# A change to a kernel

A Trainium2 kernel in raw Bass. Each change is traced through the code before it is run; then its result is given, and at the end why.

## The inputs

From the reference program:

~~~python
kernel_name = 'mk_gnn_preln_d2_gnn_r8_45eb65'
~~~

The reference program's inputs, by name, type and shape:

~~~text
x: float32 [12500, 64]
src: int32 [200000]
dst: int32 [200000]
edge_attr_64: float32 [200000, 64]
L0_gnn_W1l: float32 [64, 64]
L0_gnn_W1r: float32 [64, 64]
L0_gnn_b1: float32 [64]
L0_gnn_W2l: float32 [64, 64]
L0_gnn_W2r: float32 [64, 64]
L0_gnn_b2: float32 [64]
L1_gnn_W1: float32 [192, 64]
L1_gnn_b1: float32 [64]
L1_gnn_W2: float32 [64, 64]
L1_gnn_b2: float32 [64]
~~~

## The kernel

This version passes the check below. Parts that the changes do not touch are left out, as marked.

~~~python
from contextlib import ExitStack
import concourse.bass as bass
from concourse import mybir
P = 128
N = 12500
E = 200000
D = 64
D1 = D + 1
BT = 30
BE = BT * P
NB = -(-E // BE)
FULL = E // BE
REST = E - FULL * BE
W = P
W_SHIFT = 7
WINDOWS = N // W + 1
ROWS = WINDOWS * W
# ... lines 18 to 20 left out
SW = 2 * W
SW_SHIFT = 8
SRC_WINDOWS = -(-N // SW)
GU = 7
NG = SRC_WINDOWS // GU
SLOTS = SRC_WINDOWS * P
RING_ROWS = SLOTS + BE
NONE = 16384
STEPS = ((0, 2), (2, 4), (4, 6), (6, 7))
FETCHED = 2
ET = 6
ES = BT // ET
# ... lines 33 to 36 left out
CH = 8
ZC = 1264
PT = 10
PIECES = BT // PT
AT = 9
QUAD = 4
# ... lines 43 to 56 stand in the diff
AX = mybir.AxisListType.X
F32 = mybir.dt.float32
BF16 = mybir.dt.bfloat16
# ... lines 60 to 64 left out
class Own:
    def __init__(self, nc, own, name):
        self.nc, self.own, self.name, self.all = nc, own, name, []
    def tmp(self, s, shape, dt=F32):
        return self.own.enter_context(self.nc.sbuf_tensor(f"{self.name}_{s}", shape, dt))
    def psum(self, s, shape, dt=F32):
        return self.own.enter_context(self.nc.psum_tensor(f"{self.name}_{s}", shape, dt))
# ... lines 72 to 83 left out
def wait_alone(eng, sem, value):
    if not isinstance(value, int):
        value = eng.to_reg(value)
    eng.wait_ge(sem, 1)
    eng.wait_ge(sem, value)
# ... lines 89 to 92 left out
def in_rings(eng, count, ring, body, rounds=1):
# ... lines 94 to 113 left out
        part = slice(i * n, (i + 1) * n)
# ... lines 115 to 121 left out
        part = slice(i * n, (i + 1) * n)
# ... lines 123 to 142 left out
    def __init__(self, k, o):
        self.parts = 7
        self.square = k.own
        self.sum, self.var, self.root, self.rough, self.fix = (o.tmp(t, [P, WINDOWS]) for t in ("sum", "var", "root", "rough", "fix"))
        self.step, self.centred, self.squared, self.var_ready, self.root_ready = o.sems("step", "centred", "squared", "var_ready", "root_ready")
def constants(nc, ctx, k):
    def sb(name, shape, dt=F32):
        return ctx.enter_context(nc.sbuf_tensor(name, shape, dt))
    def dram(name, shape, dt=F32):
        return nc.dram_tensor(name, shape, dt).ap()
    def sem(name):
        return ctx.enter_context(nc.semaphore(name))
    k.got_landed = several(NG, sem, "got_landed")
    k.missed_landed = {name: [sem(f"{name}_{what}_landed") for what in ("got", "other", "attr")] for name in ("missed1", "missed2", "missed3")}
    k.ident = sb("ident", [P, P])
# ... lines 158 to 163 left out
    k.node_of = sb("node_of", [P, 2])
# ... lines 165 to 181 left out
    k.parts = sb("parts", [P, WINDOWS, PARTS, D], BF16)
# ... lines 183 to 185 left out
    k.slot_rows = dram("slot_rows", [NB, SLOTS], BF16)
# ... lines 187 to 212 left out
        half = len(tile_groups)
# ... lines 214 to 218 left out
        blocks_made, blocks_stored, offset_landed, row_landed, zeros_stored, w_turned, step, d_rows_made, d_rows_stored = o.sems(
            "blocks_made", "blocks_stored", "offset_landed", "row_landed", "zeros_stored", "w_turned", "step", "d_rows_made", "d_rows_stored")
# ... lines 221 to 379 left out
    def __init__(self, k, rows, index, edge_attr):
        self.k, self.rows, self.index = k, rows, index
        self.attr = edge_attr[0:FULL * BE, :].rearrange("(p t) d -> p t d", t=ET)
        self.loaded, self.tiles = 0, 0
    def load(self, eng, upto):
        while self.loaded < min(upto, EARLY_LAST):
            if self.loaded >= EARLY_BUFS:
                self.wait_chunk(eng, self.loaded - EARLY_BUFS)
            self.load_to(eng, self.loaded, self.rows[self.loaded % EARLY_BUFS])
            self.loaded += 1
    def load_to(self, eng, c, rows):
        at = (ES * FIRST_EARLY + c) * P
# ... lines 392 to 397 left out
        pool.indirect_dma_start(self.k.early_sorted, bass.IndirectOffsetOnAxis(ap=index, axis=0),
                                rows[:, t, :], None).then_inc(self.k.early_scattered[c % EARLY_BUFS], 16)
    def scatter(self, pool, tiles):
        for at in range(self.tiles, min(self.tiles + tiles, EARLY_LAST * ET)):
            self.send(pool, at // ET, at % ET, self.rows[at // ET % EARLY_BUFS], self.index[:, at:at + 1])
            self.tiles = at + 1
# ... lines 404 to 407 left out
    def __init__(self, nc, own, k):
        o = Own(nc, own, "early")
        self.k = k
        self.pairs = [(e, min(e + 2, EARLY)) for e in range(0, EARLY, 2)]
        self.dst_rows = o.tmp("dst_rows", [2 * SRC_WINDOWS, len(self.pairs), P], BF16)
        self.turn_ps = o.psum("turn_ps", [P, 1024], BF16)
        self.index_made, self.turned, self.kept, self.stored = o.sems("index_made", "turned", "kept", "stored")
        own.callback(o.clear)
# ... lines 416 to 448 left out
        staged, turned, h_t_ready, product, kept = o.sems("staged", "turned", "h_t_ready", "product", "kept")
# ... lines 450 to 593 left out
class Sorting:
    def __init__(self, k, o):
        self.k = k
        self.member, self.planes = o.tmp("member", [P, BT, SRC_COLS], BF16), o.tmp("planes", [P, BT, 2, SRC_COLS], BF16)
        self.number = pair(o.tmp, "number", [P, 3, BT, QUAD], BF16)
        self.earlier, self.tile_rows = o.tmp("earlier", [BT, SRC_WINDOWS], BF16), o.tmp("tile_rows", [BT, BT, P], BF16)
        self.ranks = o.tmp("ranks", [P, BT, SRC_WINDOWS], BF16)
        self.rank, self.rank_quads, self.rank_of = o.tmp("rank", [P, BT]), o.tmp("rank_quads", [P, BT, QUAD], BF16), o.tmp("rank_of", [P, NB, BT], BF16)
        self.missed = o.tmp("missed", [P, 1])
        self.hot = o.tmp("slot_hot", [P, BT, P], BF16)
        self.slot_now = o.tmp("slot_now", [P, SRC_WINDOWS], BF16)
        self.row = o.tmp("slot_row", [SRC_WINDOWS, P], BF16)
        self.count_ps, self.rank_ps, self.slot_ps = o.psum("count_ps", [P, 512]), o.psum("rank_ps", [P, 512]), o.psum("slot_ps", [P, 512])
        self.row_ps = o.psum("row_ps", [P, 1024], BF16)
        self.numbered, self.member_made, self.planes_made, self.counted, self.earlier_kept, self.ranked, self.ranks_kept, self.chosen_made = o.sems(
            "numbered", "member_made", "planes_made", "counted", "earlier_kept", "ranked", "ranks_kept", "chosen_made")
        self.rank_taken, self.rank_kept, self.rank_spread, self.hot_made, self.scattered, self.slots_taken, self.row_turned, self.row_made = o.sems(
            "rank_taken", "rank_kept", "rank_spread", "slot_hot_made", "scattered", "slots_taken", "row_turned", "row_made")
        self.tables_made, self.row_stored, self.missed_summed, self.step = o.sems("tables_made", "row_stored", "missed_summed", "sort_step")
# ... lines 613 to 628 left out
        made = dve.tensor_tensor(self.planes[:, :, i, :].rearrange("p t (n q) -> p t n q", q=QUAD), self.member[:].rearrange("p t (n q) -> p t n q", q=QUAD),
                                 wide(self.number[h][:, 1 + i], 2, shape), ALU.mult)
# ... lines 631 to 653 left out
        to = self.rank_ps[:, 0:PT * SRC_WINDOWS].rearrange("p (t w) -> p t w", w=SRC_WINDOWS)
# ... lines 655 to 685 left out
    def scatter(self, pe, c, n, j):
        if j == 0:
            pe.wait_ge(self.planes_made, c + 1)
            if n >= 1:
                pe.wait_ge(self.slots_taken, c)
        pe.wait_ge(self.hot_made, PIECES * c + j + 1)
        to = self.slot_ps[:, 0:2 * SRC_WINDOWS].rearrange("p (i w) -> p i w", i=2)
        for t in range(j * PT, (j + 1) * PT):
            mm = pe.matmul(to, self.hot[:, t, :], self.planes[:, t, :, 0:SRC_WINDOWS], start=(t == 0), stop=(t == BT - 1))
        if j == PIECES - 1:
            mm.then_inc(self.scattered, 1)
# ... lines 697 to 723 left out
        for i, part in enumerate((slice(0, n), slice(n, NB))):
# ... lines 725 to 729 left out
    def count_missed(self, dve):
        flags = self.planes[:].rearrange("p t i w -> p (t i w)")[:, 0:NB * BT]
        dve.wait_ge(self.scattered, NB)
# ... lines 733 to 738 left out
        pe.wait_ge(self.step, 10)
        pe.matmul(self.rank_ps[0:1, 0:1], self.missed[:], self.k.iota[:, 1:2], start=True, stop=True).then_inc(self.missed_summed, 1)
def conv(nc, k, name, sorting):
# ... lines 742 to 748 stand in the diff
        assert all(len(s) == ns for s in steps) and 2 * bs % banks == 0 and bs % bufs == 0
        s = Sorting(k, o) if sorting else None
        home = (0, 1, 2, 0, 1, 2, 1) if sorting else (0, 1, 2, 3, 0, 1, 2)
        hot_t, hot_d = several(max(home) + 1, o.tmp, "hot_t", [P, 2, most], BF16), several(max(home) + 1, o.tmp, "hot_d", [P, GU, SW], BF16)
        lane = home if sorting else tuple(range(NG))
        since, since_row = ([min(n for n in range(1, NG + 1) if of[g - n] == of[g]) for g in range(NG)] for of in (home, lane))
        slot_row = several(max(lane) + 1, o.tmp, "slot_row", [P, most], BF16)
# ... lines 756 to 762 left out
        got, index = [o.tmp(f"got{g}", [P, n, PARTS * D + 2], BF16) for g, n in enumerate(fetched)], pair(o.tmp, "index", [P, NG, FETCHED], U32)
        got_landed, done = k.got_landed, 0 if sorting else NB
# ... lines 765 to 772 left out
        landed = several(NG, o.sem, "landed")
        begun, hot_t_made, hot_d_made, expanded, copied, reduced, summed, dst_ready, moved, added = o.sems(
            "begun", "hot_t_made", "hot_d_made", "expanded", "copied", "reduced", "summed", "dst_ready", "moved", "added")
# ... lines 776 to 799 left out
        def _(sp):
            def load(b, n):
                if sorting:
                    s.store_row(sp, b)
                    sp.wait_ge(s.row_stored, 16 * (b + 1))
                for g in range(NG):
                    if n >= 1 or g >= since_row[g]:
                        sp.wait_ge(hot_t_made, NG * b + g - since_row[g] + 1)
                    n_cols = (GU - fetched[g]) * P
                    sp.dma_start(slot_row[lane[g]][:, 0:n_cols], k.slot_rows[bass.ds(b, 1), g * GU * P:g * GU * P + n_cols].to_broadcast([P, n_cols])).then_inc(landed[g], 16)
            def clear_early(e):
                to = k.early_sorted[bass.ds(RING_ROWS * e, SLOTS), :].rearrange("(p r) d -> p (r d)", p=P)
# ... lines 812 to 815 left out
            if sorting:
# ... lines 817 to 819 left out
                with sp.Fori(1 + EARLY, NB) as b:
                    load(b, MANY)
                sp.wait_ge(zeros_stored, 16 * EARLY)
            else:
                to = k.sorted.rearrange("(p r) d -> p (r d)", p=P)
                pieces = RB * RING_ROWS * D // P // ZC
                for b in range(1, NB):
# ... lines 827 to 834 stand in the diff
            pool.memset(k.acc[:], 0.0).then_inc(begun, 1)
            if sorting:
                pool.tensor_copy(s.tile_rows[:], wide(k.ident_b[0:BT, 0:BT], 2, [BT, BT, P])).then_inc(s.tables_made, 1)
            pool.memset(zero[:], 0.0).then_inc(zero_made, 1)
            def number_rows(b, h, n):
# ... lines 840 to 845 left out
                pool.tensor_copy(index[h][:], row_no[:]).then_inc(index_made, 1)
            def fetch(b, h, n):
# ... lines 848 to 850 left out
                for g in range(NG):
                    if n >= 1:
                        wait_alone(pool, reduced, NG * (b - 1) + g + 1)
                    for f in range(fetched[g]):
                        at = FETCHED - fetched[g] + f
                        pool.indirect_dma_start(got[g][:, f, 0:PARTS * D], None, k.parts_table, bass.IndirectOffsetOnAxis(ap=index[h][:, g, at:at + 1], axis=0)).then_inc(got_landed[g], 16)
# ... lines 857 to 860 left out
            if sorting:
                with pool.Fori(1, NB // 2) as i:
                    for h in range(2):
                        fetch(2 * i + h, h, MANY)
# ... lines 865 to 871 stand in the diff
            def expand(b, h, n, i):
                g, (u0, u1) = i // ns, steps[i // ns][i % ns]
                if i % ns == 0:
                    pe.wait_ge(hot_t_made, NG * b + g + 1)
                if n >= 1 or i >= 2:
                    pe.wait_ge(copied, bs * b + i - 1)
                for u in range(u0, u1):
                    at = (u - u0) * PARTS * D
                    for v in range(2):
                        mm = pe.matmul(rows_ps[(bs * h + i) % banks][:, at:at + PARTS * D], hot_t[home[g]][:, v, u * P:(u + 1) * P],
                                       k.parts[:, 2 * (GU * g + u) + v].rearrange("p i d -> p (i d)"), start=(v == 0), stop=(v == 1))
                mm.then_inc(expanded, 1)
            def reduce(b, h, n, i):
                g, (u0, u1) = i // ns, steps[i // ns][i % ns]
                if i % ns == 0:
                    pe.wait_ge(hot_d_made, NG * b + g + 1)
                if i == 0 and n >= 2:
# ... lines 889 to 895 stand in the diff
                        mm = pe.matmul(sums[h][:, v * wide_cols:(v + 1) * wide_cols], hot_d[home[g]][:, u, v * P:(v + 1) * P], row,
                                       start=(i == 0 and u == 0 and v == 0), stop=(i == bs - 1 and u == GU - 1), skip_group_check=True)
                if i % ns == ns - 1:
                    mm.then_inc(reduced, 1)
            def move(b, n):
                pe.wait_ge(summed, b + 1)
                if n >= 1:
                    pe.wait_ge(added, b)
                to = [moved_ps[:, v * cols:(v + 2) * cols] for v in range(2)]
                of = block_sum[:, :, 0:cols]
                pe.matmul(to[0].rearrange("p (v d) -> p v d", v=2), moved_to[:, 0:P], of, start=True, stop=False, skip_group_check=True)
                pe.matmul(to[1].rearrange("p (v d) -> p v d", v=2), moved_to[:, P:SW], of, start=False, stop=True, skip_group_check=True).then_inc(moved, 1)
# ... lines 908 to 1000 left out
        def _(dve):
# ... lines 1002 to 1079 left out
            in_turn(dve, first, second)
            take(NB - 1, (NB - 1) % 2, MANY)
            add(NB - 1, MANY)
# ... lines 1083 to 1092 stand in the diff
        self.q = j if isinstance(b, int) and b == 0 else ES * b + j - (ES - 1)
        self.times = b if j else b + 1
class Slot:
    def __init__(self, part, next_part, group, turned, number=None):
        self.part, self.next_part, self.turned, self.number = part, next_part, turned, number
        self.ahead, self.now, self.one_back, self.two_back, self.before = (group(d) for d in (1, 0, -1, -2, -NG))
def wait_positive(eng, sem, value):
    if not isinstance(value, int) or value > 0:
        eng.wait_ge(sem, value)
def sum_edges(nc, k, edge_attr):
    with ExitStack() as own:
# ... lines 1104 to 1107 left out
        home, home_of_part = (0, 1, 2, 0, 1, 2, 1), (0, 1, 0, 1, 0)
        since = [min(n for n in range(1, NG + 1) if home[g - n] == home[g]) for g in range(NG)]
        since_part = [min(n for n in range(1, ES + 1) if home_of_part[j - n] == home_of_part[j]) for j in range(ES)]
        b_win, index = several(ES, o.tmp, "b_win", [P, PARTS * D], BF16), several(RB, o.tmp, "index", [P, BT], U32)
        edges, slot_row = several(NG, o.tmp, "edges", [P, GU, D]), several(NG, o.tmp, "slot_row", [P, GU * P], BF16)
        hot_t, hot = several(max(home) + 1, o.tmp, "hot_t", [P, 2, GU * P], BF16), several(max(home) + 1, o.tmp, "hot", [P, GU, SW], BF16)
        parts = several(max(home) + 1, o.tmp, "parts", [P, GU, PARTS, D1], BF16)
        src_of = pair(o.tmp, "src_of", [P, SRC_WINDOWS, QUAD], BF16)
        distance, minus_node, one = o.tmp("distance", [P, GU * P], BF16), o.tmp("minus_node", [P, 1]), o.tmp("one", [P, 1])
# ... lines 1117 to 1120 left out
        attr_ps, rows_ps, nodes_ps = o.psum("attr_ps", [P, QUAD, P]), o.psum("rows_ps", [P, CH, D]), o.psum("nodes_ps", [P, 512])
        nodes = nodes_ps[:, 0:SW // 2]
        a_ps, sums = several(max(home) + 1, o.psum, "a_ps", [P, CH, D]), pair(o.psum, "sums", [P, 512])
        attr_landed, dst_landed, b_landed, scattered = (several(ES, o.sem, s) for s in ("attr_landed", "dst_landed", "b_landed", "scattered"))
        edges_landed, row_landed, early_dst_landed = (several(n, o.sem, s) for n, s in ((NG, "edges_landed"), (NG, "row_landed"), (EARLY_ROWS, "early_dst_landed")))
        turned, attr_ready, hot_b_made, product, rows_ready, index_made = o.sems("turned", "attr_ready", "hot_b_made", "product", "rows_ready", "index_made")
        split, a_first, a_second, src_ready, rest_landed, nodes_kept = o.sems("split", "a_first", "a_second", "src_ready", "rest_landed", "nodes_kept")
        hot_t_made, expanded, totaled, first_made, left_made, second_made, third_made, summed, added = o.sems(
            "hot_t_made", "expanded", "totaled", "first_made", "left_made", "second_made", "third_made", "summed", "added")
        scalars_made, distant, other_made = o.sems("scalars_made", "distant", "other_made")
        early_turned, early_ready, early_used, early_hot_made, early_hot_used, early_b_landed = o.sems(
            "early_turned", "early_ready", "early_used", "early_hot_made", "early_hot_used", "early_b_landed")
# ... lines 1133 to 1174 stand in the diff
            return NB - 1 if isinstance(group.index, int) and group.index == 0 else group.index - 1
        @block.sync
        def _(sp):
            last = edge_attr[FULL * BE:FULL * BE + REST_P * ET, :].rearrange("(p t) d -> p (t d)", t=ET)
            rest = edge_attr[FULL * BE + REST_P * ET:E, :].rearrange("(p t) d -> p (t d)", p=1)
            most = REST_P // 16 * 16
            def load(part):
                b, j = part.b, part.j
                again = not isinstance(b, int) or b >= 2 or b == 1 and j == 0
                at = NB - 1 if isinstance(b, int) and b == 0 else b - 1
                before = Part(b - 1, j, None)
                if again:
                    sp.wait_ge(turned, before.q + 1)
                if isinstance(b, int) and b == 0:
                    sp.dma_start(attr[j][REST_P:REST_P + 1, 0:REST_T * D], rest).then_inc(rest_landed, 16)
                    sp.dma_start(attr[j][most:REST_P, :], last[most:REST_P, :]).then_inc(rest_landed, 16)
                    sp.wait_ge(rest_landed, 32)
                    sp.dma_start(attr[j][0:most, :], last[0:most, :]).then_inc(attr_landed[j], 16)
                else:
                    sp.dma_start(attr[j][:], edge_attr[0:FULL * BE, :].rearrange("(p t) d -> p (t d)", t=ET)[bass.ds((ES * at + j) * P, P), :]).then_inc(attr_landed[j], 16)
                if again:
                    sp.wait_ge(product, before.q + 1)
                least = sp.value_load(k.block_row[0:1, bass.ds(ES * at + (NB + j), 1)], min_val=0, max_val=N)
                sp.dma_start(b_win[j][:], k.b_table[bass.ds(least, P), :]).then_inc(b_landed[j], 16)
                if again:
                    sp.wait_ge(hot_b_made, before.q + 1)
                sp.dma_start(dst_row[j][:], k.dst_rows[bass.ds(at, 1), j * ET * P:(j + 1) * ET * P].to_broadcast([P, ET * P])).then_inc(dst_landed[j], 16)
# ... lines 1202 to 1222 stand in the diff
                if group.early:
# ... lines 1224 to 1235 stand in the diff
            def slot(s):
                if s.number == 1 - NG:
                    for j in range(1, ES):
                        k.early.load_to(sp, EARLY * ES - ES + j, rows[j])
                if s.part is not None:
                    load(s.part)
                if s.now is not None:
                    take(s.now, s.before)
            in_turn(sp, slot)
        @block.gpsimd
        def _(pool):
            def slot(s):
                if s.number == 1 - NG:
                    pool.wait_ge(late_made, 1)
                    for j in range(1, ES):
                        for t in range(ET):
                            k.early.send(pool, EARLY * ES - ES + j, t, rows[j], late_index[:, (j - 1) * ET + t:(j - 1) * ET + t + 1])
                if s.part is None:
                    return
                b, j = s.part.b, s.part.j
# ... lines 1256 to 1263 stand in the diff
                    at = j * ET + t
                    pool.indirect_dma_start(k.sorted, bass.IndirectOffsetOnAxis(ap=index[s.part.ring][0:used, at:at + 1], axis=0), rows[j][0:used, t, :], None).then_inc(scattered[j], 16)
            in_turn(pool, slot)
            k.early.wait_all(pool, EARLY * ES)
            for s in range(ES):
                pool.wait_ge(scattered[s], 16 * ET * Part(NORMAL - 1, s, None).times)
        @block.tensor
        def _(pe):
            pe.sem_inc(expanded, NG)
            pe.sem_inc(summed, 2 * NG)
            def turn(part, now):
                pe.wait_ge(attr_landed[part.j], 16 * part.times)
# ... lines 1276 to 1278 left out
                for i in range(ET // 2):
                    mm = pe.transpose(attr_ps[:, i, :], attr[part.j][:, i * P:(i + 1) * P], k.ident[:])
                mm.then_inc(turned, 1)
            def products(part):
                q, j = part.q, part.j
                to = home_of_part[j]
                pe.wait_ge(attr_ready, q + 1)
                wait_positive(pe, rows_ready, q)
                for i in range(ET // 2):
                    pe.matmul(rows_ps[:, 2 * i:2 * i + 2, :], attr_t[to][:, i, :], k.edge_attr_w[:], start=(i == 0), stop=False, skip_group_check=True)
                pe.wait_ge(hot_b_made, q + 1)
                pe.wait_ge(b_landed[j], 16 * part.times)
                for t in range(ET):
                    for i in range(PARTS):
                        mm = pe.matmul(rows_ps[:, t, :], hot_b[to][:, t * P:(t + 1) * P], b_win[j][:, i * D:(i + 1) * D],
# ... lines 1294 to 1311 stand in the diff
                        units, half = (slice(2 * i, 2 * i + 2), slice(0, 2)) if i < QUAD - 1 else (slice(GU - 1, GU), slice(1, 2))
                        mm = pe.matmul(a_ps[at][:, units, :], early_t[:, i, :], k.edge_attr_w[:, half, :], start=(i == 0), stop=False, skip_group_check=True)
                    mm.then_inc(early_used, 1)
                    if g == 0:
                        pe.wait_ge(early_b_landed, 16 * (group.index + 1))
                    pe.wait_ge(early_hot_made, group.done)
                    for u in range(GU):
                        for v in range(2):
                            for i in range(PARTS):
                                mm = pe.matmul(a_ps[at][:, u, :], early_hot[:, v, u * P:(u + 1) * P], early_b[:, v, i * D:(i + 1) * D], start=False, stop=False, skip_group_check=True)
                    mm.then_inc(early_hot_used, 1)
                for u in range(GU):
                    for v in range(2):
                        for i in range(PARTS):
                            first = v == 0 and i == 0 and not group.early
                            mm = pe.matmul(a_ps[at][:, u, :], hot_t[at][:, v, u * P:(u + 1) * P], k.parts[:, 2 * (GU * g + u) + v, i, :],
# ... lines 1328 to 1343 stand in the diff
                if s.number == -NG:
                    turn(s.part, None)
                if s.next_part is not None:
                    turn(s.next_part, s.now)
                if s.part is not None:
                    products(s.part)
                if s.two_back is not None:
                    sum_up(s.two_back)
                if s.ahead is not None and s.ahead.early:
                    early_turn(s.ahead, s.turned)
                if s.now is not None:
                    expand(s.now)
# ... lines 1356 to 1359 left out
        def _(act):
            def turned_back(part):
                act.wait_ge(turned, part.q + 1)
                wait_positive(act, product, part.q + 1 - since_part[part.j])
                act.copy(attr_t[home_of_part[part.j]][:], attr_ps[:, 0:ET // 2, :]).then_inc(attr_ready, 1)
            def rest(part):
                b, j = part.b, part.j
                act.wait_ge(product, part.q + 1)
                if isinstance(b, int) and b == 1 and j:
                    k.early.wait_chunk(act, EARLY * ES - ES + j)
# ... lines 1370 to 1397 stand in the diff
                wait_positive(act, early_used, group.done - 1)
                act.copy(early_t[:], attr_ps[:]).then_inc(early_ready, 1)
            def split_first(i):
                part = slice(i * GW, (i + 1) * GW)
                act.copy(k.parts[:, part, 0, :], own_a[:, part, :]).then_inc(a_first, 1)
            def split_second(i):
                part = slice(i * GW, (i + 1) * GW)
                act.wait_ge(split, 2 * i + 1)
                act.copy(k.parts[:, part, 1, :], left[i % 2][:]).then_inc(a_second, 1)
            def slot(s):
# ... lines 1408 to 1436 left out
            final = group_at(NG * NB - 1)
# ... lines 1438 to 1440 left out
        def _(dve):
            dve.tensor_scalar(minus_node[:], k.node_of[:, 1:2], -1.0, None, ALU.mult).then_inc(scalars_made, 1)
            dve.memset(one[:], 1.0).then_inc(scalars_made, 1)
            dve.tensor_scalar(late_index[:], k.place[:, FIRST_EARLY + EARLY - 1, ET:BT], float((EARLY - 1) * RING_ROWS), None, ALU.add).then_inc(late_made, 1)
# ... lines 1445 to 1447 left out
            dve.sem_inc(hot_t_made, NG)
            dve.sem_inc(third_made, NG + 1)
            dve.sem_inc(added, 2)
            def make_hot_b(part):
                j = part.j
                dve.wait_ge(dst_landed[j], 16 * part.times)
                wait_positive(dve, product, part.q + 1 - since_part[j])
                dve.tensor_scalar(hot_b[home_of_part[j]][:], dst_row[j][:], k.node_of[:, 0:1], None, ALU.is_equal).then_inc(hot_b_made, 1)
# ... lines 1456 to 1464 stand in the diff
                dve.wait_ge(a_first, i + 1)
                dve.tensor_tensor(left[i % 2][:], own_a[:, part, :], k.parts[:, part, 0, :], ALU.subtract).then_inc(split, 1)
# ... lines 1467 to 1476 stand in the diff
                dve.wait_ge(early_dst_landed[r], 16 * (len(range(r, NG, EARLY_ROWS)) * group.index + g // EARLY_ROWS + 1))
                wait_positive(dve, early_hot_used, group.done - 1)
                for v in range(2):
# ... lines 1480 to 1501 stand in the diff
                g = group.g
# ... lines 1503 to 1509 stand in the diff
                    make_index(s.part)
                if s.number == -NG:
# ... lines 1512 to 1515 left out
                    make_hot_b(s.next_part)
                if s.one_back is not None:
# ... lines 1518 to 1524 stand in the diff
                if s.ahead is not None and s.now is not None and s.ahead.early:
                    make_early_hot(s.ahead)
# ... lines 1527 to 1530 left out
                if s.number == -1:
                    dve.wait_ge(split, 2 * GROUPS)
                    link(dve, dve.memset(acc[:], 0.0), added, 3)
                    make_hot_t(s.ahead)
                    make_early_hot(s.ahead)
            in_turn(dve, slot)
            final = group_at(NG * NB - 1)
# ... lines 1538 to 1545 stand in the diff
        half, per_bank = SRC_WINDOWS, GU
        src_i, dst_i, key = (o.tmp(s, [P, BT], I32) for s in ("src_i", "dst_i", "key"))
        row_no, other_no, attr_no = (o.tmp(s, [P, BT], U32) for s in ("row_no", "other_no", "attr_no"))
        real, missed, key_window, key_node = (o.tmp(s, [P, BT]) for s in ("real", "missed", "key_window", "key_node"))
        edge_no, block_start = o.tmp("edge_no", [P, BT]), o.tmp("block_start", [P, NB])
        got, other, attr = o.tmp("got", [P, PARTS, D], BF16), o.tmp("other", [P, PARTS, D], BF16), o.tmp("attr", [P, P])
# ... lines 1552 to 1554 left out
        attr_ps = o.psum("attr_ps", [P, 512])
        table_stored, tables_made, ids_landed, ids_taken, index_made = o.sems("table_stored", "tables_made", "ids_landed", "ids_taken", "index_made")
        got_landed, other_landed, attr_landed = k.missed_landed[name]
        rows_taken = o.sem("rows_taken")
        turned, attr_ready, attr_product, spread_made, product, cleared, added, counted, step = o.sems(
# ... lines 1560 to 1693 left out
def program(nc, io, out):
    k = Core()
    shape = [P, GW, D]
    with ExitStack() as ctx:
# ... lines 1698 to 1715 left out
        with ExitStack() as own:
            k.own = own.enter_context(nc.sbuf_tensor("own_part", [P, WINDOWS, D], F32))
            k.numbers = own.enter_context(nc.sbuf_tensor("numbers", [P, NB, 3, BT], BF16))
            k.src_window, k.src_no, k.dst_no = (k.numbers[:, :, i, :] for i in range(3))
            with nc.sbuf_tensor("centred", [P, WINDOWS, D], F32) as k.centred:
# ... lines 1721 to 1724 left out
            rows = [own.enter_context(nc.sbuf_tensor(f"early_rows{i}", [P, ET, D], F32)) for i in range(EARLY_BUFS)]
# ... lines 1726 to 1730 left out
            with nc.sbuf_tensor("centred2", [P, WINDOWS, D], F32) as k.centred:
# ... lines 1732 to 1755 left out
~~~

## The check

Each version is built for the chip and then run in the instruction-level simulator with its race detector on. The run must end, and the outputs must be finite and agree with the reference within bounds. A version can fail by a data race, a semaphore race, a deadlock, NaN or inf, wrong values, a read of memory that it has not written, or a refusal by the build. The simulator fills memory that was never written with NaN and refuses most reads of bytes that still belong to an earlier tile.

## Change 1, to the kernel above

~~~diff
--- before.py
+++ after.py
@@ -43,14 +43,15 @@
 SRC_COLS = -(-SRC_WINDOWS // QUAD) * QUAD
 PARTS = 3
 EPS = 1e-5
-EARLY, ROUND, ROUNDS, AHEAD, STARTED, EARLY_AT = 7, 7, 6, 3, 4, 2
+EARLY, ROUND, ROUNDS, STARTED = 10, 5, 8, 3
+LONG = (ROUND + 1) * NG
 NORMAL, FIRST_EARLY, RB = NB - EARLY, FULL - EARLY, ROUND
-EARLY_BUFS, BETWEEN, AFTER = 4, 5, 3
+EARLY_BUFS, BETWEEN, AFTER, EACH = 4, 5, 3, 4
 ZE = 112
 EARLY_LAST = EARLY * ES - (ES - 1)
 EARLY_ROWS = 3
 assert GROUPS * GW == WINDOWS and NG * GU == SRC_WINDOWS and PIECES * PT == BT and NB == FULL + 1 and NB % 2 == 1 and REST <= SUB
-assert AHEAD + (ROUND + 1) * ROUNDS + 2 == NB and STARTED + ROUND * ROUNDS == NORMAL and EARLY == ROUNDS + 1 and AHEAD == EARLY_AT + 1
+assert 1 + (ROUND + 1) * ROUNDS + 4 == NB and STARTED + ROUND * ROUNDS == NORMAL and EARLY == ROUNDS + 2
 assert 1 << W_SHIFT == W and 1 << SW_SHIFT == SW and SRC_WINDOWS * SW == ROWS
 ALU = mybir.AluOpType
 ACT = mybir.ActivationFunctionType
@@ -742,7 +743,7 @@
     with ExitStack() as own:
         o = Own(nc, own, name)
         cols = D1 if sorting else D
-        fetched = [1 + g % 2 for g in range(NG)]
+        fetched = [1 + g % 2 if sorting else 1 for g in range(NG)]
         steps = [[(u, min(u + 2, GU - n)) for u in range(0, GU - n, 2)] for n in fetched]
         ns = len(steps[0])
         bs, cut, banks, bufs, most = NG * ns, 8, 2 if sorting else 3, 3, (GU - min(fetched)) * P
@@ -827,8 +828,8 @@
                     load(b, MANY)
                     if b <= pieces:
                         sp.dma_start(to[:, (b - 1) * ZC:b * ZC], zero[:]).then_inc(zeros_stored, 16)
-                    if b % 3 == 0:
-                        k.early.load(sp, BETWEEN + EARLY_BUFS + (b // 3 - 2))
+                    if b >= 3:
+                        k.early.load(sp, BETWEEN + 2 + EACH * b // ET)
                 sp.wait_ge(zeros_stored, 16 * pieces)
         @block.gpsimd
         def _(pool):
@@ -865,7 +866,7 @@
             else:
                 for b in range(2, NB - 1):
                     fetch(b, b % 2, MANY)
-                    k.early.scatter(pool, 2)
+                    k.early.scatter(pool, EACH)
             fetch(NB - 1, (NB - 1) % 2, MANY)
         @block.tensor
         def _(pe):
@@ -889,7 +890,7 @@
                     pe.wait_ge(summed, b - 1)
                 here = [(u, rows[i % bufs][:, u - u0, 0:wide_cols]) for u in range(u0, u1)]
                 if i % ns == ns - 1 and fetched[g]:
-                    pe.wait_ge(got_landed[g], 16 * fetched[g] * (done + b + 1))
+                    pe.wait_ge(got_landed[g], 16 * fetched[g] * (b + 1) + 16 * (1 + g % 2) * done)
                     here += [(GU - fetched[g] + f, got[g][:, f, 0:wide_cols]) for f in range(fetched[g])]
                 for u, row in here:
                     for v in range(2):
@@ -1083,10 +1084,11 @@
             if sorting:
                 s.count_missed(dve)
 class Group:
-    def __init__(self, item, g, early, index, parity, ring):
-        self.item, self.g, self.early, self.index, self.parity, self.ring = item, g, early, index, parity, ring
-        self.number = NG * item + g
-        self.done = NG * index + g + 1
+    def __init__(self, number, turn, r, g, early, index, done, item, tally, ring, opens, closes):
+        self.number, self.turn, self.r, self.g = number, turn, r, g
+        self.early, self.index, self.done, self.ring = early, index, done, ring
+        self.item, self.tally, self.opens, self.closes = item, tally, opens, closes
+        self.parity = 1 if closes else 0
 class Part:
     def __init__(self, b, j, ring, read=None):
         self.b, self.j, self.ring, self.read = b, j, ring, read
@@ -1133,42 +1135,44 @@
         block = own.enter_context(nc.Block())
         own_a = acc[:].rearrange("p w d -> p (w d)")[:, 0:WINDOWS * D].rearrange("p (w d) -> p w d", d=D)
         def group_at(at):
-            item, g = at // NG, at % NG
-            if item < 0 or item >= NB:
+            if at < 0 or at >= NG * NB:
                 return None
-            if item < AHEAD:
-                index = max(item - 1, 0)
-                return Group(item, g, item == 0, index, item % 2, index)
-            return round_group((item - AHEAD) // (ROUND + 1), (item - AHEAD) % (ROUND + 1) * NG + g)
+            if at < NG:
+                return Group(at, 1, at, at, True, 0, at + 1, 0, at, None, True, True)
+            return round_group(0, at - NG)
         def round_group(i, s):
-            w, g = s // NG, s % NG
-            item, parity = AHEAD + (ROUND + 1) * i + w, (AHEAD + w) % 2
-            if w == EARLY_AT:
-                return Group(item, g, True, i + 1, parity, None)
-            n = AHEAD - 1 + w - (1 if w > EARLY_AT else 0)
-            return Group(item, g, False, ROUND * i + n, parity, n % RB)
+            d, s = s // LONG, s % LONG
+            pair_no, at = s // (2 * NG), s % (2 * NG)
+            g, side = at // 2, at % 2
+            early = pair_no == 1 and side == 0
+            n = (side, 2, 3 + side)[pair_no]
+            before = (at + 1, 2 * NG + g + 1, 3 * NG + at + 1)[pair_no]
+            index = i + (d + 1) if early else ROUND * i + (ROUND * d + n)
+            done = NG * i + (NG * (d + 1) + g + 1) if early else ROUND * NG * i + (ROUND * NG * d + before)
+            return Group(LONG * i + (LONG * d + s + NG), LONG // NG * i + (LONG // NG * d + s // NG + 2), s % NG, g, early, index, done,
+                         6 * i + (6 * d + 2 * pair_no + side + 1), 3 * NG * i + (3 * NG * d + NG * (pair_no + 1) + g), n, side == 0, side == 1)
         def round_part(i, p):
-            n, j = p // ES, p % ES
-            w = n - (AHEAD - 1)
-            read = AHEAD + (ROUND + 1) * i + w + (1 if w >= EARLY_AT else 0)
-            return Part(ROUND * i + (n + STARTED), j, (n + STARTED) % RB, read)
+            d, m, j = p // (ROUND * ES), p // ES % ROUND, p % ES
+            return Part(ROUND * i + (ROUND * d + STARTED + m), j, (STARTED + m) % RB, 6 * i + (6 * d + (1, 1, 3, 3, 5)[m]))
         def in_turn(eng, slot):
             taken = {-NG: (0, 0)}
             taken.update({1 - NG + j: (1, j) for j in range(ES)})
-            taken.update({2 * (ES * m + j) + 1: (2 + m, j) for m in range(2) for j in range(ES)})
-            def at_start(at):
-                return Part(*taken[at], taken[at][0]) if at in taken else None
+            taken.update({1 + j: (2, j) for j in range(ES)})
+            starts = {1 + p * LONG // (ROUND * ES): p for p in range(ROUND * ES)}
+            def part_at(at):
+                if at in taken:
+                    return Part(*taken[at], taken[at][0])
+                return round_part(0, starts[at - NG]) if at - NG in starts else None
             def of_round(i, s):
-                return round_part(i, starts[s]) if s in starts else None
-            for at in range(-NG, AHEAD * NG):
-                slot(Slot(at_start(at), at_start(at + 1), lambda d: group_at(at + d), at_start(max(t for t in taken if t <= at + 1)), at))
-            long = NG * (ROUND + 1)
-            starts = {1 + p * long // (ROUND * ES): p for p in range(ROUND * ES)}
-            with eng.Fori(0, ROUNDS) as i:
-                for s in range(long):
-                    slot(Slot(of_round(i, s), of_round(i, s + 1), lambda d: round_group(i, s + d), of_round(i, max(t for t in starts if t <= s + 1))))
-            for at in range(NG * (AHEAD + (ROUND + 1) * ROUNDS), NG * NB):
-                slot(Slot(None, None, lambda d: group_at(at + d), None, at))
+                return round_part(i, ROUND * ES + starts[s]) if s in starts else None
+            for at in range(-NG, NG + LONG):
+                turned = max(t for t in range(-NG, at + 2) if part_at(t) is not None)
+                slot(Slot(part_at(at), part_at(at + 1), lambda d: group_at(at + d), part_at(turned), at))
+            with eng.Fori(0, ROUNDS - 1) as i:
+                for s in range(LONG):
+                    slot(Slot(of_round(i, s), of_round(i, s + 1), lambda d: round_group(i, LONG + s + d), of_round(i, max(t for t in starts if t <= s + 1))))
+            for at in range(NG + LONG * ROUNDS, NG * NB):
+                slot(Slot(None, None, lambda d: group_at(at + d), round_part(ROUNDS - 1, ROUND * ES - 1), at))
         def block_of(group):
             if group.early:
                 return group.index + FIRST_EARLY
@@ -1202,21 +1206,24 @@
             def early_row(e, g):
                 sp.dma_start(early_dst[g % EARLY_ROWS][:], k.early_dst[bass.ds(e, 1), g * GU * P:(g + 1) * GU * P].to_broadcast([P, GU * P])).then_inc(early_dst_landed[g % EARLY_ROWS], 16)
             def take(group, before):
-                g, item = group.g, group.item
+                g, r = group.g, group.r
+                made = group.number + 1
+                if not isinstance(made, int):
+                    made = sp.to_reg(made)
                 if g == 0 and not group.early:
                     both = [16 * ET * (group.index + 1), 16 * ET * group.index]
                     if not isinstance(group.index, int):
                         both = [sp.to_reg(v) for v in both]
                     for s in range(ES):
                         wait_positive(sp, scattered[s], both[min(s, 1)])
-                if g == 0 and group.early and not isinstance(item, int):
+                if g == 0 and group.early and not (isinstance(group.index, int) and group.index == 0):
                     for j in range(1, ES):
                         k.early.wait_chunk(sp, EARLY * ES - ES + j)
-                    sp.wait_ge(expanded, NG * (item - 3) + 2 * NG)
-                sp.wait_ge(hot_t_made, group.number + 1)
-                sp.wait_ge(other_made, group.number + 1)
-                sp.dma_start(slot_row[g][:], k.slot_rows[bass.ds(block_of(group), 1), g * GU * P:(g + 1) * GU * P].to_broadcast([P, GU * P])).then_inc(row_landed[g], 16)
-                if before is None and g >= NG - 2:
+                    sp.wait_ge(expanded, group.number + 1 - 2 * NG + NG)
+                sp.wait_ge(hot_t_made, made)
+                sp.wait_ge(other_made, made)
+                sp.dma_start(slot_row[r][:], k.slot_rows[bass.ds(block_of(group), 1), g * GU * P:(g + 1) * GU * P].to_broadcast([P, GU * P])).then_inc(row_landed[r], 16)
+                if before is None and r >= NG - 2:
                     sp.wait_ge(split, 2 * GROUPS)
                 if before is not None:
                     sp.wait_ge(early_turned if before.early else totaled, before.done)
@@ -1224,12 +1231,12 @@
                     of = k.early_sorted[bass.ds(RING_ROWS * group.index, SLOTS), :]
                 else:
                     of = k.sorted[group.ring * RING_ROWS:group.ring * RING_ROWS + SLOTS, :]
-                sp.dma_start(edges[g][:], of.rearrange("(i w) d -> i w d", w=SRC_WINDOWS)[:, g * GU:(g + 1) * GU, :]).then_inc(edges_landed[g], 16)
+                sp.dma_start(edges[r][:], of.rearrange("(i w) d -> i w d", w=SRC_WINDOWS)[:, g * GU:(g + 1) * GU, :]).then_inc(edges_landed[r], 16)
                 if group.early and g < EARLY_ROWS:
                     early_row(group.index, g)
-                if before is not None and before.early and g + EARLY_ROWS < NG:
+                if before is not None and before.early and before.g + EARLY_ROWS < NG:
                     sp.wait_ge(early_hot_made, before.done)
-                    early_row(before.index, g + EARLY_ROWS)
+                    early_row(before.index, before.g + EARLY_ROWS)
                 if group.early and g == 0:
                     least = sp.value_load(k.block_row[0:1, bass.ds(group.index + ((1 + ES) * NB + FIRST_EARLY), 1)], min_val=0, max_val=N)
                     sp.dma_start(early_b[:], k.b_table[bass.ds(least, SW), :].rearrange("(v p) d -> p v d", v=2)).then_inc(early_b_landed, 16)
@@ -1256,8 +1263,8 @@
                 if j == 0:
                     wait_alone(pool, index_made, b + 1)
                     if s.part.read is not None:
-                        for g in range(NG):
-                            pool.wait_ge(edges_landed[g], 16 * (s.part.read + 1))
+                        for landed in edges_landed:
+                            pool.wait_ge(landed, 16 * s.part.read)
                 wait_alone(pool, rows_ready, s.part.q + 1)
                 used = REST_P + 1 if isinstance(b, int) and b == 0 else P
                 for t in range(ET):
@@ -1294,18 +1301,18 @@
                                        start=False, stop=(t == ET - 1 and i == PARTS - 1), skip_group_check=True)
                 mm.then_inc(product, 1)
             def early_turn(group, part):
-                pe.wait_ge(edges_landed[group.g], 16 * (group.item + 1))
+                pe.wait_ge(edges_landed[group.r], 16 * group.turn)
                 pe.wait_ge(attr_ready, part.q + 1)
                 wait_positive(pe, early_ready, group.done - 1)
                 for i in range(QUAD):
                     u = min(2 * i, GU - 2)
-                    mm = pe.transpose(attr_ps[:, i, :], edges[group.g][:, u:u + 2, :].rearrange("p u d -> p (u d)"), k.ident[:])
+                    mm = pe.transpose(attr_ps[:, i, :], edges[group.r][:, u:u + 2, :].rearrange("p u d -> p (u d)"), k.ident[:])
                 mm.then_inc(early_turned, 1)
             def expand(group):
-                g, at = group.g, home[group.g]
+                g, at = group.g, home[group.r]
                 pe.wait_ge(hot_t_made, group.number + 1 + NG)
                 pe.wait_ge(other_made, group.number + 1 + NG)
-                pe.wait_ge(third_made, group.number + 1 - since[g] + NG + 1)
+                pe.wait_ge(third_made, group.number + 1 - since[group.r] + NG + 1)
                 if group.early:
                     pe.wait_ge(early_ready, group.done)
                     for i in range(QUAD):
@@ -1328,16 +1335,17 @@
                                            start=first, stop=(v == 1 and i == PARTS - 1), skip_group_check=group.early)
                 mm.then_inc(expanded, 1)
             def sum_up(group):
-                at = home[group.g]
+                at = home[group.r]
                 pe.wait_ge(third_made, group.number + 1 + NG + 1)
                 for w in range(2 * GU):
                     u, v, half = w // 2, w % 2, w // GU
-                    if w % GU == 0:
-                        pe.wait_ge(added, 2 * group.number + half + 2)
+                    if w % GU == 0 and group.opens:
+                        pe.wait_ge(added, 2 * group.tally + half + 2)
                     to = sums[half][:, (w % GU) * D1:(w % GU + 1) * D1]
                     for i in range(PARTS):
                         n = D1 if i == 0 else D
-                        mm = pe.matmul(to[:, 0:n], hot[at][:, u, v * P:(v + 1) * P], parts[at][:, u, i, 0:n], start=(i == 0), stop=(i == PARTS - 1), skip_group_check=True)
+                        mm = pe.matmul(to[:, 0:n], hot[at][:, u, v * P:(v + 1) * P], parts[at][:, u, i, 0:n], start=(group.opens and w % GU == 0 and i == 0),
+                                       stop=(group.closes and w % GU == GU - 1 and i == PARTS - 1), skip_group_check=True)
                     if w % GU == GU - 1:
                         mm.then_inc(summed, 1)
             def slot(s):
@@ -1370,28 +1378,28 @@
                 wait_positive(act, scattered[j], 16 * ET * (part.times - 1))
                 act.copy(rows[j][:], rows_ps[:, 0:ET, :]).then_inc(rows_ready, 1)
             def take_src(group):
-                wait_alone(act, third_made, group.number + 1)
+                wait_alone(act, third_made, group.number + NG)
                 act.copy(src_of[group.parity][:], wide(k.slot_src[:, bass.ds(block_of(group), 1), :].rearrange("p b w -> p (b w)"), 2, [P, SRC_WINDOWS, QUAD])).then_inc(src_ready, 1)
             def first_part(group):
-                g, at = group.g, home[group.g]
+                g, at = group.g, home[group.r]
                 if group.early:
                     act.wait_ge(expanded, group.number + 1 + NG)
                 else:
                     act.wait_ge(totaled, group.done)
-                act.wait_ge(summed, 2 * (group.number + 1 - since[g] + NG))
+                act.wait_ge(summed, 2 * (group.number + 1 - since[group.r] + NG))
                 act.activation(parts[at][:, :, 0, 0:D], a_ps[at][:, 0:GU, :], ACT.Relu).then_inc(first_made, 1)
             def second_part(group):
-                at = home[group.g]
+                at = home[group.r]
                 act.wait_ge(left_made, group.number + 1)
                 act.copy(parts[at][:, :, 1, 0:D], a_ps[at][:, 0:GU, :]).then_inc(second_made, 1)
             def distances(group):
-                act.wait_ge(row_landed[group.g], 16 * (group.item + 1))
+                act.wait_ge(row_landed[group.r], 16 * group.turn)
                 act.wait_ge(other_made, group.number + NG)
-                act.activation(distance[:], slot_row[group.g][:], ACT.Square, bias=minus_node[:]).then_inc(distant, 1)
+                act.activation(distance[:], slot_row[group.r][:], ACT.Square, bias=minus_node[:]).then_inc(distant, 1)
             def other_half(group):
-                g, at = group.g, home[group.g]
+                g, at = group.g, home[group.r]
                 act.wait_ge(distant, group.number + 1)
-                act.wait_ge(expanded, group.number + 1 - since[g] + NG)
+                act.wait_ge(expanded, group.number + 1 - since[group.r] + NG)
                 act.activation(hot_t[at][:, 1, :], distance[:], ACT.Relu, bias=one[:], scale=-1.0).then_inc(other_made, 1)
             def early_back(group):
                 act.wait_ge(early_turned, group.done)
@@ -1456,9 +1464,9 @@
             def make_index(part):
                 b = part.b
                 at = NB - 1 if isinstance(b, int) and b == 0 else b - 1
-                if not isinstance(b, int):
+                if not isinstance(b, int) or b >= STARTED:
                     for s in range(ES):
-                        dve.wait_ge(scattered[s], 16 * ET * Part(b - 3, s, None).times)
+                        dve.wait_ge(scattered[s], 16 * ET * Part(b - 2, s, None).times)
                 dve.tensor_scalar(index[part.ring][:], k.place[:, bass.ds(at, 1), :].rearrange("p b t -> p (b t)"), float(part.ring * RING_ROWS), None, ALU.add).then_inc(index_made, 1)
             def split_rest(i):
                 part = slice(i * GW, (i + 1) * GW)
@@ -1467,10 +1475,10 @@
                 dve.wait_ge(a_second, i + 1)
                 dve.tensor_tensor(k.parts[:, part, 2, :], left[i % 2][:], k.parts[:, part, 1, :], ALU.subtract).then_inc(split, 1)
             def make_hot_t(group):
-                g, at = group.g, home[group.g]
-                dve.wait_ge(row_landed[g], 16 * (group.item + 1))
-                dve.wait_ge(expanded, group.number + 1 - since[g] + NG)
-                dve.tensor_scalar(hot_t[at][:, 0, :], slot_row[g][:], k.node_of[:, 0:1], None, ALU.is_equal).then_inc(hot_t_made, 1)
+                g, at = group.g, home[group.r]
+                dve.wait_ge(row_landed[group.r], 16 * group.turn)
+                dve.wait_ge(expanded, group.number + 1 - since[group.r] + NG)
+                dve.tensor_scalar(hot_t[at][:, 0, :], slot_row[group.r][:], k.node_of[:, 0:1], None, ALU.is_equal).then_inc(hot_t_made, 1)
             def make_early_hot(group):
                 g = group.g
                 r = g % EARLY_ROWS
@@ -1480,22 +1488,22 @@
                     made = dve.tensor_scalar(early_hot[:, v, :], early_dst[r][:], k.node_of[:, v:v + 1], None, ALU.is_equal)
                 made.then_inc(early_hot_made, 1)
             def add_edges(group):
-                g, at = group.g, home[group.g]
-                dve.wait_ge(edges_landed[g], 16 * (group.item + 1))
+                g, at = group.g, home[group.r]
+                dve.wait_ge(edges_landed[group.r], 16 * group.turn)
                 dve.wait_ge(expanded, group.number + 1 + NG)
-                dve.tensor_tensor(a_ps[at][:, 0:GU, :], a_ps[at][:, 0:GU, :], edges[g][:], ALU.add).then_inc(totaled, 1)
+                dve.tensor_tensor(a_ps[at][:, 0:GU, :], a_ps[at][:, 0:GU, :], edges[group.r][:], ALU.add).then_inc(totaled, 1)
             def rest_of_first(group):
-                at = home[group.g]
+                at = home[group.r]
                 dve.wait_ge(first_made, group.number + 1)
                 dve.scalar_tensor_tensor(a_ps[at][:, 0:GU, :], a_ps[at][:, 0:GU, :], 0.0, parts[at][:, :, 0, 0:D], ALU.max, ALU.subtract).then_inc(left_made, 1)
             def make_hot(group):
-                g, at = group.g, home[group.g]
+                g, at = group.g, home[group.r]
                 if g == 0:
                     dve.wait_ge(src_ready, group.item + 1)
-                dve.wait_ge(summed, 2 * (group.number + 1 - since[g] + NG))
+                dve.wait_ge(summed, 2 * (group.number + 1 - since[group.r] + NG))
                 same_number(dve, hot[at], nodes.bitcast(BF16), src_of[group.parity], g)
             def third_part(group):
-                at = home[group.g]
+                at = home[group.r]
                 dve.wait_ge(second_made, group.number + 1)
                 dve.tensor_tensor(parts[at][:, :, 2, 0:D], a_ps[at][:, 0:GU, :], parts[at][:, :, 1, 0:D], ALU.subtract).then_inc(third_made, 1)
             def add_sums(group):
@@ -1503,7 +1511,7 @@
                 for half in range(2):
                     part = acc[:, (2 * g + half) * GU:(2 * g + half + 1) * GU, :]
                     dve.wait_ge(summed, 2 * (group.number + NG) + half + 1)
-                    dve.wait_ge(added, 2 * group.number + half + 2)
+                    dve.wait_ge(added, 2 * group.tally + half + 2)
                     dve.tensor_tensor(part, part, sums[half][:, 0:GU * D1].rearrange("p (w d) -> p w d", d=D1), ALU.add).then_inc(added, 1)
             def slot(s):
                 if s.part is not None and s.part.j == 0:
@@ -1518,7 +1526,7 @@
                     rest_of_first(s.one_back)
                     make_hot(s.one_back)
                     third_part(s.one_back)
-                if s.two_back is not None:
+                if s.two_back is not None and s.two_back.closes:
                     add_sums(s.two_back)
                 if s.now is not None and not s.now.early:
                     add_edges(s.now)
@@ -1538,8 +1546,7 @@
             rest_of_first(final)
             make_hot(final)
             third_part(final)
-            for at in (NG * NB - 2, NG * NB - 1):
-                add_sums(group_at(at))
+            add_sums(final)
 def add_missed(nc, k, name, io, table, cols, edges):
     with ExitStack() as own:
         o = Own(nc, own, name)
~~~

### Trace

1. Hunks in order.
 - Constants: EARLY 10, ROUND 5, ROUNDS 8, STARTED 3, LONG 42, EACH 4.
 - `conv`: `fetched` is 1 everywhere when not sorting; this touches `got`, `steps`, `n_cols`.
 - SP `early.load` bound and pool `early.scatter` count.
 - PE threshold on `got_landed`.
 - `Group`, `round_group`, `round_part`, `in_turn`: two blocks interleaved per pair.
 - SP `take`: `slot_row[r]`, `edges[r]`, early rows.
 - Pool: `edges_landed` threshold.
 - PE: `sums` accumulates over a pair; `added` uses `tally`.
 - ACT: `take_src` threshold.
 - DVE: `make_index` wait, `add_sums` only on `closes`, one final `add_sums`.

2. Constants. NB = 53, NG = 7, ES = 5. 1+6·8+4 = 53; 3+5·8 = 43 = NORMAL; EARLY = 8+2. The asserts hold. `pieces` = 5·10112·64/128/1264 = 20, below 52. `pairs` becomes 5, and `turn_ps` has room for 5·128 = 640 of its 1024 columns.

3. `fetched` all 1: steps (0,2),(2,4),(4,6), so ns = 3 and bs = 21; 42 % 3 and 21 % 3 are 0. `most` stays 768. The last step adds u = 6 from `got`, so `stop` at u == GU-1 is reached. Is `got_landed`, shared by both convs, counted right? The sorting conv leaves 16·(1+g%2)·53, and the second adds 16 per block. The new wait `16 * fetched[g] * (b + 1) + 16 * (1 + g % 2) * done` is exactly that. The DVE lines using `fetched` are left out.

4. Can `early.load` and `early.scatter` block one another? At block b SP loads up to 7+4b//6 chunks, so it waits on chunks 0..2+4b//6, at most 18+4b tiles. Taking BETWEEN as 30 tiles sent earlier, the pool has sent 30+4(b'-1) after block b', which reaches 18+4b at b' = b-2. The pool at b' needs 26+4b' tiles loaded, and SP at b'-2 has at least 37+4(b'-2). Each needs only older work of the other. At b = 3 that is 9 chunks, needing the first 5. About 46 tiles remain after the conv, against 56 before the change; their lines are left out.

5. Numbering. Groups 0..6 are early block 0. Round d starts at 7+42d: offsets 0..13 hold blocks 5d and 5d+1; 14..27 hold early d+1 and 5d+2; 28..41 hold 5d+3 and 5d+4. Number = 42(i+d)+s+7, r = number % 7, turn = number//7+1, all consistent. The tail 343..370 holds blocks 40, 41, early 9, 42: all 43 normal and 10 early blocks. `done` for normal groups runs 1..14, 15..21, 22..35 per round; early counts 7(d+1)+g+1. Both follow processing order. Fori covers rounds 1 to 7.

6. Ring reuse. Block 5d+3+m overwrites the ring of the block five earlier. m=0,1: last read number 42d+6, and read 6d+1 covers numbers below 42d+7. m=2,3: last 42d+20, read 6d+3 covers below 42d+21. m=4: last 42d+34, read 6d+5 covers below 42d+35. Each bound covers its last read. `index[ring]`: block 5 reuses slot 0 in the static part, and `b >= STARTED` now waits for block 3's scatters there.

7. Is a block scattered before it is consumed? The last parts sit at offsets 7, 16, 24, 32, 41; their blocks start at 28, 29, 42, 43, 57. Blocks 0, 1, 2 finish at slots -7, -2, 5 and start at 7, 8, 22. SP's `load` in slot 8 needs part (2,0)'s product from slot 1. DVE slot 3 needs SP's `take(8)` for early row 4; slot 1 precedes slot 3, so no cycle.

8. Early rows. In a round the early group E sits every second number. Row g+3 is issued in `take(E+1)`, whose `before` is E-6, early with g three lower. DVE needs it in slot E-1; `take(E+1)` needs `early_hot_made` and `early_turned` of E-6, done in slot E-7. Reuse of `early_b`: `expanded` at least number-6 includes the preset 7, so groups through number-14 are finished; the previous early block ended 30 back, or 15 back for index 1 at number 21. That closes it.

9. `attr_ps`: `early_turn` waits `attr_ready` of the newest turned part; the tail passes `round_part(7, 24)`, block 42, j 4. In the other direction PE's `expand` of an early group waits `early_ready` before any later turn; a turn in the same slot gets `s.now`, with its wait left out.

10. `sums`: can a bank mix pairs? The opening matmul at w%7 = 0, i = 0 has `start`; the Trainium skill's PSUM page says this clears the written bits of the whole bank on the quadrants written. The other windows then overwrite and later add, and the closing group adds onto all of them. Before opening tally T, half h, PE waits added at least 2T+h+2: preset 2, the memset's increment, and adds through (T-1, h). So the previous pair's read is complete. No other matmul printed writes `sums` between the sides. `add_sums` runs once per tally, waiting `summed` 2(number+7)+half+1 of the closing group, which is incremented by both sides. The same g on both sides means the same `acc` windows.

11. `src_of`: parity 0 for opens, 1 for closes. A new pair's side 0 at number n overwrites data last read for n-2; side 1 likewise. `wait_alone(act, third_made, group.number + NG)` with preset 8 means groups through n-2 finished `third_part`, which follows `make_hot` on DVE. For number 8, the last parity-1 user is group 6. Could that wait deadlock? For a call made on the current group, DVE finished n-2 one slot earlier. The call line is left out, and a call on `ahead` before `second_part` would matter; the printed lines do not show that.

12. The end: group 370 has s = 27 in round 8, g 6, closing; 369 only opens, so `add_sums(final)` alone is right. 368 is added in slot 370. `make_hot` at g == 0 waits item+1, and items run 6(i+d)+2·pair+side+1, in the order of first use.

13. `slot_row[r]` and `edges[r]`: SP waits for number-7's hot rows, other half, and `totaled` or `early_turned` at `before.done`, selected by whether that group is early. All r-indexed consumers use `turn`.

14. Weighing: the riskiest new access is the accumulation of two blocks in one `sums` bank, closed by `opens`/`closes` and the `tally` waits. Every printed count agrees with its writer. The remaining doubt lies in left-out ACT slot lines and the early tail. The forecast is a pass.

Verdict before the run: it passes the check (chance of passing: 79 in 100).

### Result

The version passed the check. It also gave the right result on a Trainium2 chip.

## Why change 1 passed

A near version failed with a data race:

~~~text
RaceCondition: Single-core race (core 0)
READ(conv2_got1) without proper synchronization with prior op WRITE(conv2_got1) that updates got_landed1 to 1712, but this READ only waited on got_landed1 >= 1696. The prior op is SDMA packets on SWDGE queue 0 (qPoolDynamic) engines 0,1,2,3,4,5,6,7,8,9,10,11,12,13,14,15 (#561 on engine 0).
Prior Instruction I-8234 :  PL DMACopy out=[dt.bfloat16@conv2_got1_set:[[194, 128], [1, 192]]] in=[dt.bfloat16@parts_table_set:[[192, 12544], [1, 192]], dt.uint32@conv2_index0_set+3:[[14, 128], [1, 1]], R[Pool_last_index_8232]] queue=qPoolDynamic mode=Copy oob_is_err=True cce_op=AluOpType.bypass single_packet=False ant_dge_precooked=False  update:S[got_landed1]+=16
[cut]
~~~

From that version to this one (the hunks that bear on the fault; 4 others are left out):

~~~diff
--- before.py
+++ after.py
@@ -891,5 +891,5 @@
                 here = [(u, rows[i % bufs][:, u - u0, 0:wide_cols]) for u in range(u0, u1)]
                 if i % ns == ns - 1 and fetched[g]:
-                    pe.wait_ge(got_landed[g], 16 * fetched[g] * (done + b + 1))
+                    pe.wait_ge(got_landed[g], 16 * fetched[g] * (b + 1) + 16 * (1 + g % 2) * done)
                     here += [(GU - fetched[g] + f, got[g][:, f, 0:wide_cols]) for f in range(fetched[g])]
                 for u, row in here:
~~~

The place that could most easily break is the PE wait on `got_landed[g]`, one semaphore array shared by both convs through `k.got_landed`. The change sets `fetched` to 1 in the second conv but leaves 1 + g % 2 in the sorting one. For g = 1 the sorting conv issues two fetches per block over 53 blocks, so it leaves 16·2·53 = 1696. Block 0 of the second conv raises that to 1712.

The near version kept `16 * fetched[g] * (done + b + 1)`: for b = 0 that is 16·54 = 864, already met, and it would reach only 16·106 = 1696 at the last block. The message names the pair: the Pool DMA that writes `conv2_got1` takes the semaphore to 1712, while the read was covered only to 1696. No wait therefore covered the fetch.

The passing line `16 * fetched[g] * (b + 1) + 16 * (1 + g % 2) * done` gives 1712 for g = 1 and b = 0, exactly the count once that DMA's full increment of 16 has arrived. The Trainium skill's DMA page states the deciding rule: only the full count means that all data landed.

Four other hunks between the two versions are left out; the message names `conv2_got1` as the racing tensor and `got_landed1` as its semaphore, which the printed hunk waits on.

The trace in hindsight. Step 3 decided it: it asked whether the shared `got_landed` is counted right and found 16·(1+g%2)·53 left over, which the new threshold adds.

One unproved step. Step 4: "Taking BETWEEN as 30 tiles" is an assumption. BETWEEN = 5 chunks of ET = 6 tiles do make 30, but the lines that would send them earlier are left out; the margin there rests on that.

Steps 3, 9, 11 and 14 leave DVE, PE and ACT lines unseen; the pass settles those doubts for the simulator, and the chip run gave the right result. Step 10's `sums` argument recounts: preset 2, the memset's increment and two adds per tally meet 2T + h + 2.

To carry over. When a change alters how many DMAs one phase issues on a semaphore that an earlier phase also used without a clear, recompute the wait as the earlier phase's real total plus the new per-trip count.
